# Retention scores as three float32r products from split q and k, with the low halves placed over the spent rotation buffer

A Trainium2 kernel in raw Bass, reviewed for correctness before it was run.

## The reference

~~~python
import numpy as np
import jax
import jax.numpy as jnp
def _softmax(x, axis=-1):
    return jax.nn.softmax(x, axis=axis)
def _gelu(x):
    return jax.nn.gelu(x, approximate=True)
def _silu(x):
    return jax.nn.silu(x)
def _sigmoid(x):
    return jax.nn.sigmoid(x)
def _layernorm(x, axis=-1, eps=1e-05):
    m = jnp.mean(x, axis=axis, keepdims=True)
    v = jnp.var(x, axis=axis, keepdims=True)
    return (x - m) / jnp.sqrt(v + eps)
def _scatter_add(tgt, idx, src, axis=0):
    return tgt.at[idx].add(src)
def _segment_sum(src, seg, n):
    return jax.ops.segment_sum(src, seg, n)
kernel_name = 'mk_prb_d1_jaxref_r8_591e25'
def setup_inputs(seed: int=0):
    np.random.seed(seed)
    _w = jnp.asarray
    def _L0_attn_setup():
        import jax, jax.numpy as jnp
        import numpy as np
        EPS = 1e-05
        def xpos_rotate(x, offset=0, conjugate=False):
            b, s, h, dh = x.shape
            expoent = jnp.arange(0, dh, 2, dtype=jnp.float32) / dh
            angle = 10.0 ** (-4.0 * expoent)
            if conjugate:
                angle = -angle
            pos = jnp.arange(offset, s + offset, dtype=jnp.float32)
            nangle = pos[:, None] * angle[None, :]
            sin = jnp.sin(nangle)[None, :, None, :]
            cos = jnp.cos(nangle)[None, :, None, :]
            x0 = x[..., 0::2]
            x1 = x[..., 1::2]
            rot = jnp.stack([x0 * cos - x1 * sin, x0 * sin + x1 * cos], axis=-1)
            return rot.reshape(b, s, h, dh)
        def decay_mask(nseq, scale):
            idx = jnp.arange(nseq)
            diff = idx[:, None] - idx[None, :]
            mask = (diff >= 0).astype(scale.dtype)
            diff_c = jnp.maximum(diff, 0).astype(scale.dtype)
            logd = diff_c[None, :, :] * jnp.log(scale)[:, None, None]
            return jnp.exp(logd) * mask[None, :, :]
        def group_norm(R, gamma, beta, nheads):
            b, s, d = R.shape
            dh = d // nheads
            Rg = R.reshape(b, s, nheads, dh)
            mu = jnp.mean(Rg, axis=-1, keepdims=True)
            var = jnp.var(Rg, axis=-1, keepdims=True)
            Rn = (Rg - mu) * jax.lax.rsqrt(var + EPS)
            Rn = Rn * gamma.reshape(1, 1, nheads, dh) + beta.reshape(1, 1, nheads, dh)
            return Rn.reshape(b, s, d)
        key = jax.random.key(seed)
        ks = jax.random.split(key, 7)
        b, s, d, h = (2, 256, 128, 16)
        dh = d // h
        x = jax.random.normal(ks[0], (b, s, d), dtype=jnp.float32)
        std_qkv = float(np.sqrt(2.0 / (dh + d)))
        std_o = float(np.sqrt(2.0 / (d + d)))
        WQ = jax.random.normal(ks[1], (h, dh, d), dtype=jnp.float32) * std_qkv
        WK = jax.random.normal(ks[2], (h, dh, d), dtype=jnp.float32) * std_qkv
        WV = jax.random.normal(ks[3], (h, dh, d), dtype=jnp.float32) * std_qkv
        WO = jax.random.normal(ks[4], (d, d), dtype=jnp.float32) * std_o
        gamma = jnp.ones((d,), dtype=jnp.float32)
        beta = jnp.zeros((d,), dtype=jnp.float32)
        return {'x': x, 'WQ': WQ, 'WK': WK, 'WV': WV, 'WO': WO, 'gamma': gamma, 'beta': beta}
    _L0_attn_in = _L0_attn_setup()
    def _L0_ffn_setup():
        import jax, jax.numpy as jnp
        import numpy as np
        D_MODEL = 128
        D_HIDDEN = 512
        NUM_EXPERT = 8
        TOP_K = 2
        B, N = (1, 1024)
        def _expert_mlp(x, W1, b1, W2, b2, W3, b3):
            h = jax.nn.gelu(jnp.einsum('bnd,dh->bnh', x, W1) + b1, approximate=False)
            h = jax.nn.gelu(jnp.einsum('bnh,hk->bnk', h, W2) + b2, approximate=False)
            return jnp.einsum('bnh,hd->bnd', h, W3) + b3
        key = jax.random.key(seed)
        ks = jax.random.split(key, 8)
        s1 = 1.0 / np.sqrt(D_MODEL)
        s2 = 1.0 / np.sqrt(D_HIDDEN)
        return {'x': jax.random.normal(ks[0], (B, N, D_MODEL), jnp.float32), 'expert_tokens': jax.random.normal(ks[1], (NUM_EXPERT, D_MODEL), jnp.float32), 'W1': jax.random.normal(ks[2], (NUM_EXPERT, D_MODEL, D_HIDDEN), jnp.float32) * s1, 'b1': jnp.zeros((NUM_EXPERT, D_HIDDEN), jnp.float32), 'W2': jax.random.normal(ks[3], (NUM_EXPERT, D_HIDDEN, D_HIDDEN), jnp.float32) * s2, 'b2': jnp.zeros((NUM_EXPERT, D_HIDDEN), jnp.float32), 'W3': jax.random.normal(ks[4], (NUM_EXPERT, D_HIDDEN, D_MODEL), jnp.float32) * s2, 'b3': jnp.zeros((NUM_EXPERT, D_MODEL), jnp.float32)}
    _L0_ffn_in = _L0_ffn_setup()
    _d = {'L0_attn_x': _L0_attn_in['x'], 'L0_attn_WQ': _L0_attn_in['WQ'], 'L0_attn_WK': _L0_attn_in['WK'], 'L0_attn_WV': _L0_attn_in['WV'], 'L0_attn_WO': _L0_attn_in['WO'], 'L0_attn_gamma': _L0_attn_in['gamma'], 'L0_attn_beta': _L0_attn_in['beta'], 'L0_ffn_expert_tokens': _L0_ffn_in['expert_tokens'], 'L0_ffn_W1': _L0_ffn_in['W1'], 'L0_ffn_b1': _L0_ffn_in['b1'], 'L0_ffn_W2': _L0_ffn_in['W2'], 'L0_ffn_b2': _L0_ffn_in['b2'], 'L0_ffn_W3': _L0_ffn_in['W3'], 'L0_ffn_b3': _L0_ffn_in['b3']}
    _x0 = _d['L0_attn_x']
    _d['L0_attn_x'] = jax.random.normal(jax.random.fold_in(jax.random.key(seed), 1), (8, 256, 128), dtype=_x0.dtype)
    del _x0
    return _d
def reference(L0_attn_x, L0_attn_WQ, L0_attn_WK, L0_attn_WV, L0_attn_WO, L0_attn_gamma, L0_attn_beta, L0_ffn_expert_tokens, L0_ffn_W1, L0_ffn_b1, L0_ffn_W2, L0_ffn_b2, L0_ffn_W3, L0_ffn_b3):
    def _L0_attn_ref(x, WQ, WK, WV, WO, gamma, beta):
        import jax, jax.numpy as jnp
        import numpy as np
        EPS = 1e-05
        def xpos_rotate(x, offset=0, conjugate=False):
            b, s, h, dh = x.shape
            expoent = jnp.arange(0, dh, 2, dtype=jnp.float32) / dh
            angle = 10.0 ** (-4.0 * expoent)
            if conjugate:
                angle = -angle
            pos = jnp.arange(offset, s + offset, dtype=jnp.float32)
            nangle = pos[:, None] * angle[None, :]
            sin = jnp.sin(nangle)[None, :, None, :]
            cos = jnp.cos(nangle)[None, :, None, :]
            x0 = x[..., 0::2]
            x1 = x[..., 1::2]
            rot = jnp.stack([x0 * cos - x1 * sin, x0 * sin + x1 * cos], axis=-1)
            return rot.reshape(b, s, h, dh)
        def decay_mask(nseq, scale):
            idx = jnp.arange(nseq)
            diff = idx[:, None] - idx[None, :]
            mask = (diff >= 0).astype(scale.dtype)
            diff_c = jnp.maximum(diff, 0).astype(scale.dtype)
            logd = diff_c[None, :, :] * jnp.log(scale)[:, None, None]
            return jnp.exp(logd) * mask[None, :, :]
        def group_norm(R, gamma, beta, nheads):
            b, s, d = R.shape
            dh = d // nheads
            Rg = R.reshape(b, s, nheads, dh)
            mu = jnp.mean(Rg, axis=-1, keepdims=True)
            var = jnp.var(Rg, axis=-1, keepdims=True)
            Rn = (Rg - mu) * jax.lax.rsqrt(var + EPS)
            Rn = Rn * gamma.reshape(1, 1, nheads, dh) + beta.reshape(1, 1, nheads, dh)
            return Rn.reshape(b, s, d)
        b, s, d = x.shape
        h, dh, _ = WQ.shape
        Q = jnp.einsum('bsd,hud->bshu', x, WQ)
        K = jnp.einsum('bsd,hud->bshu', x, WK)
        V = jnp.einsum('bsd,hud->bshu', x, WV)
        Q = xpos_rotate(Q)
        K = xpos_rotate(K)
        QK = jnp.einsum('bihd,bjhd->bhij', Q, K)
        scale = 1.0 - 2.0 ** (-5.0 - jnp.arange(h, dtype=jnp.float32))
        D = decay_mask(s, scale)
        QKD = QK * D[None]
        R = jnp.einsum('bhij,bjhd->bihd', QKD, V)
        R = R.reshape(b, s, d)
        R = group_norm(R, gamma, beta, h)
        y = R @ WO
        return y
    def _L0_ffn_ref(x, expert_tokens, W1, b1, W2, b2, W3, b3):
        import jax, jax.numpy as jnp
        import numpy as np
        D_MODEL = 128
        D_HIDDEN = 512
        NUM_EXPERT = 8
        TOP_K = 2
        B, N = (1, 1024)
        def _expert_mlp(x, W1, b1, W2, b2, W3, b3):
            h = jax.nn.gelu(jnp.einsum('bnd,dh->bnh', x, W1) + b1, approximate=False)
            h = jax.nn.gelu(jnp.einsum('bnh,hk->bnk', h, W2) + b2, approximate=False)
            return jnp.einsum('bnh,hd->bnd', h, W3) + b3
        scores = jnp.einsum('bnd,ed->bne', x, expert_tokens)
        _, topk_idx = jax.lax.top_k(scores, TOP_K)
        outputs = jnp.zeros_like(x)
        num_expert = W1.shape[0]
        for i in range(num_expert):
            w = jnp.mean((topk_idx == i).astype(x.dtype), axis=-1, keepdims=True)
            y = _expert_mlp(x, W1[i], b1[i], W2[i], b2[i], W3[i], b3[i])
            outputs = outputs + y * w
        return outputs
    x = L0_attn_x
    xn = _layernorm(x, axis=-1)
    x = x + _L0_attn_ref(xn, L0_attn_WQ, L0_attn_WK, L0_attn_WV, L0_attn_WO, L0_attn_gamma, L0_attn_beta) + _L0_ffn_ref(xn, L0_ffn_expert_tokens, L0_ffn_W1, L0_ffn_b1, L0_ffn_W2, L0_ffn_b2, L0_ffn_W3, L0_ffn_b3)
    return x
_drawn_inputs = setup_inputs
def setup_inputs(seed=0):
    import zlib
    import numpy as np
    out = dict(_drawn_inputs(seed))
    spreads = {'L0_attn_gamma': (1.0, 0.2),
     'L0_attn_beta': (0.0, 0.1),
     'L0_ffn_b1': (0.0, 0.392),
     'L0_ffn_b2': (0.0, 0.1),
     'L0_ffn_b3': (0.0, 0.1)}
    factors = {}
    for name, (base, spread) in spreads.items():
        noise = np.random.default_rng([zlib.crc32(name.encode()), seed]).standard_normal(out[name].shape)
        drawn = base * np.exp(spread * noise) if base else spread * noise
        out[name] = jnp.asarray(drawn.astype(out[name].dtype))
    for name, factor in factors.items():
        out[name] = (out[name] * factor).astype(out[name].dtype)
    return out
~~~

## The kernel before

This version passed the check below.

Parts that the change does not touch are left out, as marked.

~~~python
import numpy as np
import concourse.bass as bass
from concourse import mybir
F32 = mybir.dt.float32
F32R = mybir.dt.float32r
BF16 = mybir.dt.bfloat16
F16 = mybir.dt.float16
I32 = mybir.dt.int32
U32 = mybir.dt.uint32
ALU = mybir.AluOpType
ACT = mybir.ActivationFunctionType
AX = mybir.AxisListType
NTOK, D, HID, NEXP = 2048, 128, 512, 8
NB, SEQ, NHEAD = 8, 256, 16
NPAIR, NONE = 16, 7
NT = 2 * NPAIR + NONE
NTP = 40
KINDS = "PPPPSPPSPPSPPSPPSPPPPSS"
NS = len(KINDS)
SLOTS, PLACE = [], []
for kind in KINDS:
    n, ones = len(PLACE), KINDS[:len(SLOTS)].count("S")
# ... lines 23 to 28 left out
W_N = 1160
STEPS = 4
RING = (0, 1, 2, 4, 5)
GN = 14
C_ID, C_MASK, C_BLK, C_CEN = 0, 128, 256, 384
C_TAB = 512
C_P = 1536
C_IT = 1537
C_K = 1577
C_L = 1593
C_SP = 1657
C_SR = 1658
C_W = 1659
C_T = 1667
C_B = 1683
C_CM = 1687
C_N = 1815
B_IO, B_TRI, B_ONE = 0, 128, 256
B_N = 384
W_Q, W_K, W_V, W_O, W_E, W_G = 0, 128, 256, 384, 512, 520
W_A = 522
# ... lines 50 to 83 left out
def moe_retention_kernel(nc, x, wts, wa, w2, cf, cb, out):
    def at(name, cols, dt, off, parts=128):
        return nc.alloc_sbuf_tensor_at(name, [parts, cols], dt, offset=off)
    room, place = [16512], {}
    def sb(name, cols, dt=F32):
        place[name] = room[0]
        t_ = at(name, cols, dt, room[0])
        room[0] += (cols * (2 if dt in (BF16, F16) else 4) + 31) // 32 * 32
        assert room[0] <= 229368, name
        return t_
    w2h = [sb(f"w2h{i}", 2048, F32R) for i in range(3)]
    w2l = [sb(f"w2l{i}", 2048, F32R) for i in range(3)]
    raw = [at(f"raw{i}", 2048, F32, place[f"w2l{i}"]) for i in range(3)]
    was = [sb(f"wa{i}", W_N) for i in range(5)]
    xg = [sb(f"xg{i}", 128) for i in range(8)]
    xs = [sb(f"xs{i}", 128) for i in range(2)]
    xfh, xfl = ([sb(f"xf{n}{i}", 256, F32R) for i in range(2)] for n in "hl")
    w1h, w1l = ([sb(f"w1{n}{i}", 512, F32R) for i in range(2)] for n in "hl")
    g1 = sb("g1", 1024)
    h1h = [sb(f"h1h{i}", 1024, F32R) for i in range(2)]
    h1l = [sb(f"h1l{i}", 1024, F32R) for i in range(2)]
    h2 = [sb(f"h2{i}", 1024) for i in range(2)]
    hs = [sb(f"hs{i}", 512) for i in range(2)]
    g2 = sb("g2", 512)
    ys = [sb(f"ys{i}", 128) for i in range(8)]
    ident = sb("ident", 128)
    gidx, sidx = sb("gidx", NTP, U32), sb("sidx", NTP, U32)
    exi = sb("exi", 1, I32)
    cs, tab, wt = sb("cs", 384), sb("tab", 1024), sb("wt", W_A)
    small, cbs = sb("small", C_CM - C_P), sb("cbs", B_N, F16)
    vsb = sb("vsb", 2048)
    qk, qs = sb("qk", 4096), sb("qs", 4096)
    qx = [sb(f"qx{i}", 1024) for i in range(2)]
    pt = [sb(f"pt{i}", 512) for i in range(4)]
    vm = [sb(f"vm{i}", 640) for i in range(2)]
    kt, smt, ec = sb("kt", 128), sb("smt", 128), sb("ec", 8)
    rt, sq, rn, ob = sb("rt", 256), sb("sq", 256), sb("rn", 256), sb("ob", 256)
    vr, hv, yn, tn = (sb(n, 32) for n in ("vr", "hv", "yn", "tn"))
    mv, st, rstd, nb, eps = sb("mv", 32), sb("st", 96), sb("rstd", 16), sb("nb", 16), sb("eps", 2)
    xn = at("xn", 2048, F32, place["w2l2"])
    cbf = at("cbf", B_N, F32, place["w2l1"])
    xrt = at("xrt", 2048, F32, place["w2h0"])
    cen = at("cen", 128, F32, place["w2h1"])
    xnt = at("xnt", 2048, F32, place["h1l0"])
    oh = [at(f"oh{i}", 1024, F16, place["h1h0"] + 2048 * i) for i in range(4)]
    bt = at("bt", 32 * NTP, F16, place["h20"])
    pio, tio = at("pio", 1024, F16, place["h21"]), at("tio", 16 * NTP, F16, place["h21"] + 2048)
    o = [place["h20"] + 2560]
    def scratch(name, cols, dt=F32):
        t_ = at(name, cols, dt, o[0])
        o[0] += (cols * (2 if dt in (BF16, F16) else 4) + 31) // 32 * 32
        return t_
    prod = scratch("prod", 256)
    past, sel = scratch("past", 16), scratch("sel", 1)
    assert o[0] <= place["g2"]
    o[0] = place["g1"]
    sc, s0, s1, eq, cm = (scratch(n, 128) for n in ("sc", "s0", "s1", "eq", "cm"))
    pick = scratch("pick", 256)
    assert o[0] <= place["h1h0"]
    o[0] = place["g2"]
    mx = scratch("mx", 16)
    msk = scratch("msk", 128, F16)
# ... lines 146 to 149 left out
    tbe = scratch("tbe", NTP)
    assert o[0] <= place["ys0"]
    ps = [nc.alloc_psum_tensor(f"ps{i}", [128, 512], F32) for i in range(8)]
    xnd = nc.dram_tensor("xnd", (NTOK, D), F32, kind="Internal").ap()
    cmask, cblk, ccen = (cs[:, 128 * i:128 * i + 128] for i in range(3))
    pcol = small[:, C_P - C_P:C_P - C_P + 1]
    iot = small[:, C_IT - C_P:C_IT - C_P + NTP]
    half_end = small[0:NS, C_SP - C_P:C_SP - C_P + 1]
    back_end = small[0:NS, C_SR - C_P:C_SR - C_P + 1]
    k128 = small[:, C_K - C_P:C_K - C_P + 16]
    lm8 = small[:, C_L - C_P:C_L - C_P + 64]
    tok = small[:, C_T - C_P:C_T - C_P + 16]
    wgt = small[:, C_W - C_P:C_W - C_P + 8]
    own = small[:, C_B - C_P:C_B - C_P + 4]
    b_io, b_tri, b_one = (cbs[:, 128 * i:128 * i + 128] for i in range(3))
    S = nc.alloc_semaphore
    V, A, G, T, P = nc.vector, nc.scalar, nc.gpsimd, nc.tensor, nc.sync
    r3 = lambda ap, a, b: ap.rearrange("p (a b) -> p a b", a=a, b=b)
    mm = lambda o_, l, r, s=True, p=True: T.matmul(o_, l, r, start=s, stop=p, skip_group_check=True)
    d_x, d_g, d_w2, d_wa, d_qs = ([S(f"d_{n}{i}") for i in range(k)] for n, k in
                            (("x", 4), ("g", 8), ("w2", 3), ("wa", 5), ("qs", 4)))
    d_small, d_id, d_we, d_cen, d_wt, d_tab, d_cs, d_cb, d_xn, d_out, d_s = (
        S(f"d_{n}") for n in ("small", "id", "we", "cen", "wt", "tab", "cs", "cb", "xn", "out", "s"))
    v_eps, v_ec, v_bn, v_mv, v_rs, v_nb, v_xn, v_cb, v_disp, v_bt, v_oh = (
        S(f"v_{n}") for n in ("eps", "ec", "bn", "mv", "rs", "nb", "xn", "cb", "disp", "bt", "oh"))
    v_t, v_rot, v_p, v_smt, v_gn, v_rn = (S(f"v_{n}") for n in ("t", "rot", "p", "smt", "gn", "rn"))
    v_h1l, v_w2l, v_ys, v_xl, v_w1l = (S(f"v_{n}") for n in ("h1l", "w2l", "ys", "xl", "w1l"))
    a_sd, a_xn, a_ev, a_qx, a_kt, a_vm, a_rt, a_sq, a_an, a_y = (
        S(f"a_{n}") for n in ("sd", "xn", "ev", "qx", "kt", "vm", "rt", "sq", "an", "y"))
    a_xf, a_g1, a_h1h, a_h2, a_w2h, a_w1h, a_b3 = (S(f"a_{n}") for n in ("xf", "g1", "h1h", "h2", "w2h", "w1h", "b3"))
    g_vz, g_exp = S("g_vz"), S("g_exp")
    t_ec, t_u, t_sc, t_cnt, t_tb = (S(f"t_{n}") for n in ("ec", "u", "sc", "cnt", "tb"))
    t_kt, t_s, t_qk, t_av, t_cross, t_cen, t_back, t_y = (
        S(f"t_{n}") for n in ("kt", "s", "qk", "av", "cross", "cen", "back", "y"))
    t_gT, t_l1, t_l2, t_l3 = (S(f"t_{n}") for n in ("gT", "l1", "l2", "l3"))
    mvv = mv[:].rearrange("p (t k) -> p t k", k=2)
    psd = ps[3][:, 256:392]
    xt = x.rearrange("(t p) d -> p t d", p=128)
    xv = xn[:].rearrange("p (t d) -> p t d", d=128)
    ov = out.rearrange("(b p c) d -> b p c d", p=128, c=2)
    first = lambda i: SLOTS[i][0]
    last = lambda i: SLOTS[i][-1]
    wid = lambda i: 128 * len(SLOTS[i])
    ones_to = [sum(len(ts) == 1 for ts in SLOTS[:i]) for i in range(NS)]
    split = lambda i: i > 0 and len(SLOTS[i]) == 2
    split_to = [sum(split(j) for j in range(i + 1)) for i in range(NS)]
    slot_of = {t: i for i, ts in enumerate(SLOTS) for t in ts}
    TWO = [i for i in range(NS) if len(SLOTS[i]) == 2 or i in (4, 7, 10, 13, 16)]
    steps_of = {i: [2 * TWO.index(i) + 1, 2 * TWO.index(i) + 2] if i in TWO else [] for i in range(NS)}
    parts = lambda i: (steps_of[i][:1], steps_of[i][1:]) if len(SLOTS[i]) == 2 else (steps_of[i], [])
    gap = lambda i, h: parts(i)[h]
    def scored(f):
        b, k = divmod(f, STEPS)
        return [("sc", 8 * b + 2 * k + g) for g in range(4)] if b < NB and k in (0, 2) else []
    order = scored(0) + [("xt", 0), ("l1", 0), ("l1", 1), ("l2", 0), ("xt", 1)] + [("l1", t) for t in SLOTS[1]]
    order += [("xt", 2), ("l2", 1)] + scored(2)
# ... lines 206 to 215 left out
    big = {u: n for n, u in enumerate(order)}
    ring = lambda u: ps[RING[big[u] % 5]]
    def emptied(u):
        kind, t = u
        if kind == "sc":
            return ev_sem(t)
        if kind == "xt":
            return (v_xl, split_to[t]) if split(t) else (a_xf, t + 1)
        if kind == "l1":
            return a_g1, t + 1
        return a_h2, t + 1
    UNITS = [("r", 0), ("r", 1), ("r", 2), ("r", 3), ("x", 0), ("x", 1), ("q", 0), ("v", 0), ("k", 0), ("x", 2), ("q", 1),
             ("k", 1), ("v", 1), ("x", 3), ("q", 2), ("k", 2), ("v", 2), ("q", 3), ("k", 3), ("v", 3)]
    unit = {u: n for n, u in enumerate(UNITS)}
    UBANK = (0, 1, 2, 4, 5, 6, 7)
    ubank = lambda u: ps[UBANK[unit[u] % 7]]
    all_units = len(UNITS)
    ev_sem = lambda n: (v_p, n + 1)
    adds = []
    for i in range(NS):
        if i >= 2:
            adds.append(("s", i - 2))
        adds += [("y", f // STEPS - 2) for f in steps_of[i] if f % STEPS == 0 and 2 <= f // STEPS < NB + 2]
    adds += [("s", NS - 2), ("s", NS - 1)]
    added, total = {}, 0
    for u in adds:
        n = 16 * len(SLOTS[u[1]]) if u[0] == "s" else 16
        added[u] = (total, total + n)
        total += n
    D_MSK, D_POS, D_DST, D_IDX, D_ALL = 12, 18, 33, 35, 37
    def sync():
        def expert(i):
            return nc.sync.value_load(exi[i:i + 1, 0:1], min_val=0, max_val=NEXP - 1)
        def load_small(i, e):
            if i >= 5:
                P.wait_ge(v_ys, last(i - 5) + 1)
            P.dma_start(r3(was[i % 5][:], 4, W_N // 4),
                        wa[bass.ds(e, 1)].rearrange("e p (c k) -> (e p) c k", c=4)).then_inc(d_wa[i % 5], 16)
        def load_second(i, e):
            if i >= 3:
                P.wait_ge(t_l2, last(i - 3) + 1)
            P.dma_start(r3(raw[i % 3][:], 4, 512),
                        w2[bass.ds(e, 1)].rearrange("e (c p) k -> p (e c) k", p=128)).then_inc(d_w2[i % 3], 16)
        def swap(j):
            P.wait_ge(a_ev, unit["k", j] + 1)
            c = slice(1024 * j, 1024 * j + 1024)
            for h in range(2):
                P.dma_start(qs[h:128:2, c], qk[1 - h:128:2, c]).then_inc(d_qs[j], 16)
        for i in range(4):
            P.dma_start(xv[:, 4 * i:4 * i + 4, :], xt[:, 4 * i:4 * i + 4, :]).then_inc(d_x[i], 16)
        P.dma_start(small[:], cf[:, C_P:C_CM]).then_inc(d_small, 16)
        P.dma_start(cbf[:], cb).then_inc(d_cb, 16)
        P.dma_start(wt[:, 0:W_E], wts[:, 0:W_E]).then_inc(d_wt, 16)
# ... lines 269 to 271 left out
        for half in range(2):
            P.wait_ge(a_xn, 6 + 8 * half)
            ts = slice(8 * half, 8 * half + 8)
            P.dma_start(xnd.rearrange("(t p) d -> p t d", p=128)[:, ts, :], xv[:, ts, :]).then_inc(d_xn, 16)
        swap(0)
# ... lines 277 to 301 left out
            load_second(i, e)
    def scalar():
        def sqrt_x(h):
            A.wait_ge(v_mv, 2 * h + 2)
            A.activation(rstd[:, 8 * h:8 * h + 8], mvv[:, 8 * h:8 * h + 8, 1], ACT.Sqrt, bias=eps[:, 0:1]).then_inc(a_sd, 1)
        def norm_x(t):
            if t in (1, 8):
                A.wait_ge(v_nb, t // 8 + 1)
            if t % 4 == 0 or t == 1:
                A.wait_ge(t_u, unit["r", t // 4] + 1)
            c = slice(128 * t, 128 * t + 128)
            A.activation(xn[:, c], xn[:, c], ACT.Identity, bias=nb[:, t:t + 1], scale=rstd[:, t:t + 1]).then_inc(a_xn, 1)
        def empty(u):
            kind, j = u
            A.wait_ge(t_u, unit[u] + 1)
            if kind in ("r", "x", "v"):
                A.copy({"r": xrt, "x": xnt, "v": vsb}[kind][:, 512 * j:512 * j + 512], ubank(u)[:]).then_inc(a_ev, 1)
            else:
                n = 0 if kind == "q" else 256
                A.copy(r3(qk[:, 1024 * j:1024 * j + 1024], 2, 512)[:, :, n:n + 256], r3(ubank(u)[:], 2, 256)).then_inc(a_ev, 1)
        def spread_q(b):
            A.wait_ge(v_rot, b + 1)
            if b >= 2:
                A.wait_ge(t_qk, 8 * (b - 1))
            for m in range(4):
                e = A.activation(r3(qx[b % 2][:], 2, 512)[:, :, 128 * m:128 * m + 128],
                                 r3(qk[:, 512 * b:512 * b + 256], 2, 128), ACT.Copy, scale=own[:, m:m + 1])
            e.then_inc(a_qx, 1)
        def half_b3(i):
            A.wait_ge(d_wa[i % 5], 16 * (i // 5 + 1))
            b3 = was[i % 5][:, W_B3:W_B3 + 128]
            A.activation(b3, b3, ACT.Copy, scale=0.5).then_inc(a_b3, 1)
        def unpack_v(b):
            if b:
                A.wait_ge(t_av, 8 * b)
            else:
                A.wait_ge(g_vz, 2)
                A.wait_ge(a_ev, all_units)
            for c in range(2):
                e = A.copy(vm[c][:].rearrange("p (g m u) -> p g m u", g=4, m=4)[:, :, :, 0:8],
                           vsb[:, 256 * b + 128 * c:256 * b + 128 * c + 128].rearrange("p (g m u) -> p g m u", g=4, m=4))
            e.then_inc(a_vm, 1)
        def copy_kt(b):
            A.wait_ge(t_kt, b + 1)
            if b:
                A.wait_ge(t_s, b)
            A.copy(kt[:], ps[7][:, 256:384]).then_inc(a_kt, 1)
        def copy_rt(b):
            A.wait_ge(t_av, 8 * b + 8)
            if b + 1 < NB:
                A.wait_ge(t_kt, b + 2)
            if b:
                A.wait_ge(t_cen, b)
            A.copy(rt[:], ps[7][:, 0:256]).then_inc(a_rt, 1)
        def square(b):
            A.wait_ge(t_cen, b + 1)
# ... lines 358 to 363 left out
        def copy_y(b):
            A.wait_ge(t_y, b + 1)
            if b:
                A.wait_ge(d_s, added["y", b - 1][1])
            A.copy(ob[:], ps[6][:, 0:256]).then_inc(a_y, 1)
        def step(f):
            b, k = divmod(f, STEPS)
            before, here = 1 <= b <= NB, b < NB
            if k == 0:
                if before:
                    copy_rt(b - 1)
                if here:
                    copy_kt(b)
                    unpack_v(b)
            if k == 1 and before:
                square(b - 1)
            if k == 3 and before:
                affine(b - 1)
            if k == 0 and 2 <= b < NB + 2:
                copy_y(b - 2)
            if k == 2 and b + 1 < NB:
                spread_q(b + 1)
        def w2_high(i):
            A.wait_ge(d_w2[i % 3], 16 * (i // 3 + 1))
            if i >= 3:
                A.wait_ge(t_l2, last(i - 3) + 1)
            A.copy(w2h[i % 3][:], raw[i % 3][:]).then_inc(a_w2h, 1)
        def copy_xf(i):
            n = wid(i)
            A.wait_ge(t_gT, last(i) + 1)
            if i >= 2:
                A.wait_ge(t_l1, last(i - 2) + 1)
            bank = ring(("xt", i))
            if i == 0:
                A.copy(xs[0][:], bank[:, 0:128])
                A.copy(xs[1][:], bank[:, 128:256]).then_inc(a_xf, 1)
            else:
                A.copy((xfh if n == 256 else xs)[i % 2][:], bank[:, 0:n]).then_inc(a_xf, 1)
        def w1_high(i):
            A.wait_ge(d_wa[i % 5], 16 * (i // 5 + 1))
            if i >= 2:
                A.wait_ge(t_l1, last(i - 2) + 1)
            A.copy(w1h[i % 2][:], was[i % 5][:, W_1:W_1 + 512]).then_inc(a_w1h, 1)
        def gelu1(t):
            i = slot_of[t]
# ... lines 409 to 428 left out
        def h1_high(t):
# ... lines 430 to 432 left out
            if i >= 2:
                A.wait_ge(t_l2, last(i - 2) + 1)
            A.copy(h1h[i % 2][:, cols], g1[:, cols]).then_inc(a_h1h, 1)
        def gelu2(t):
            i = slot_of[t]
# ... lines 438 to 508 left out
    def vector():
# ... lines 510 to 520 left out
        def best(k):
# ... lines 522 to 530 left out
            dstep(V.tensor_tensor(eqv, pd3 if k == 0 else scv, per_t(mx[:]), ALU.is_equal))
            V.wait_ge(d_small, 16)
            chained()
            dstep(V.tensor_tensor(eqv, eqv, per_e(wgt), ALU.mult))
# ... lines 535 to 557 left out
        def slots_of_tokens():
# ... lines 559 to 563 left out
            chained()
            dstep(V.tensor_scalar(far[:], far[:], -128.0, 128.0 * (NT - 1), ALU.mult, ALU.add))
            dstep(V.tensor_tensor(s1v, r3(psd[:, 0:128], 16, 8), per_e(lim[:]), ALU.is_ge))
            chained()
            dstep(V.tensor_tensor(s1v, s1v, per_e(far[:]), ALU.mult))
            dstep(V.scalar_tensor_tensor(s0v, per_e(pc[:, 0:8]), 256.0, r3(psd[:, 0:128], 16, 8), ALU.mult, ALU.add))
            chained()
            dstep(V.tensor_tensor(s0[:], s0[:], s1[:], ALU.add))
            chained()
            dstep(V.tensor_tensor(r3(prod[:], 2, 128), r3(pick[:], 2, 128),
                                  s0[:].unsqueeze(1).to_broadcast([128, 2, 128]), ALU.mult))
            chained()
            dstep(V.tensor_reduce(dst[:], r3(prod[:], 32, 8), AX.X, ALU.add))
            chained()
            dstep(V.tensor_copy(dsi[:], dst[:]))
# ... lines 579 to 584 left out
        def tile_rows(j):
            if j == 0:
                V.wait_ge(v_disp, D_DST)
            rows = r3(bt[:, 16 * NTP * j:16 * NTP * (j + 1)], NTP, 16)
            V.tensor_tensor(rows, r3(tio[:], NTP, 16), dtf[:, 16 * j:16 * j + 16].unsqueeze(1).to_broadcast([128, NTP, 16]),
                            ALU.is_equal).then_inc(v_bt, 1)
            V.wait_ge(v_bt, 2 * j + 1)
            V.tensor_tensor(rows, rows, tok16[:, 0:16].unsqueeze(1).to_broadcast([128, NTP, 16]), ALU.mult).then_inc(v_bt, 1)
        def one_hots(q):
            V.wait_ge(v_disp, D_DST)
            V.tensor_tensor(r3(oh[q][:], 128, 8), r3(pio[:], 128, 8),
                            dpf[:, 8 * q:8 * q + 8].unsqueeze(1).to_broadcast([128, 128, 8]),
                            ALU.is_equal).then_inc(v_oh, 1)
        def wide_counts():
            V.wait_ge(d_small, 16)
            V.tensor_copy(tok16[:, 0:16], tok).then_inc(v_cb, 1)
            V.tensor_copy(r3(tio[:], NTP, 16), iot.unsqueeze(2).to_broadcast([128, NTP, 16])).then_inc(v_cb, 1)
            V.tensor_copy(r3(pio[:], 128, 8), cbf[:, 0:128].unsqueeze(2).to_broadcast([128, 128, 8])).then_inc(v_cb, 1)
        def index_lists():
            V.wait_ge(t_tb, 1)
            dstep(V.tensor_scalar(tbg[:], psd[:, 0:NTP], -1.0, 0.0, ALU.add, ALU.max))
            chained()
            dstep(V.tensor_copy(gidx[:], tbg[:]))
            dstep(V.tensor_scalar(tbe[:], psd[:, 0:NTP], 0.0, 4096.0, ALU.is_equal, ALU.mult))
            chained()
            dstep(V.tensor_tensor(sidx[:], tbe[:], tbg[:], ALU.add))
# ... lines 611 to 619 left out
        def scales(h):
            hs = slice(8 * h, 8 * h + 8)
            V.wait_ge(a_sd, h + 1)
            V.reciprocal(rstd[:, hs], rstd[:, hs]).then_inc(v_rs, 1)
            V.wait_ge(v_rs, h + 1)
            V.scalar_tensor_tensor(nb[:, hs], mvv[:, hs, 0], -1.0, rstd[:, hs], ALU.mult, ALU.mult).then_inc(v_nb, 1)
        def norm_x(t):
            V.wait_ge(t_u, unit["r", t // 4] + 1)
            c = slice(128 * t, 128 * t + 128)
            V.tensor_scalar(xn[:, c], xn[:, c], mv[:, 2 * t:2 * t + 1], rstd[:, t:t + 1], ALU.subtract,
                            ALU.mult).then_inc(v_xn, 1)
        def rotate_begin(b):
            w = slice(512 * b, 512 * b + 512)
            V.wait_ge(d_qs[b // 2], 32)
            V.wait_ge(d_tab, 16)
            V.tensor_tensor(qk[:, w], qk[:, w], tab[:, 0:512], ALU.mult).then_inc(v_t, 1)
        def rotate_end(b):
            w = slice(512 * b, 512 * b + 512)
            V.tensor_tensor(qs[:, w], qs[:, w], tab[:, 512:1024], ALU.mult).then_inc(v_t, 1)
            V.wait_ge(v_t, 2 * b + 2)
            V.tensor_tensor(qk[:, w], qk[:, w], qs[:, w], ALU.add).then_inc(v_rot, 1)
        def rotate(b):
            rotate_begin(b)
            rotate_end(b)
        def evac(n):
            V.wait_ge(t_qk, n + 1)
            if n >= 4:
                V.wait_ge(t_av, n - 3)
            V.wait_ge(d_cs, 16)
            V.tensor_tensor(r3(pt[n % 4][:], 4, 128), r3(ring(("sc", n))[:], 4, 128),
                            cmask.unsqueeze(1).to_broadcast([128, 4, 128]), ALU.mult).then_inc(v_p, 1)
        def mask_s(b):
            V.wait_ge(t_s, b + 1)
            if b:
                V.wait_ge(t_cross, b)
            V.tensor_tensor(smt[:], ps[7][:, 384:512], cblk, ALU.mult).then_inc(v_smt, 1)
        def norm(b):
            V.wait_ge(a_sq, b + 1)
            if b:
                V.wait_ge(v_rn, b)
            V.tensor_reduce(vr[:], r3(sq[:], 32, 8), AX.X, ALU.add).then_inc(v_gn, 1)
            V.wait_ge(v_gn, GN * b + 1)
            V.tensor_scalar(hv[:], vr[:], -0.0625, -0.5e-5, ALU.mult, ALU.add).then_inc(v_gn, 1)
            V.tensor_scalar(vr[:], vr[:], 0.125, 1e-5, ALU.mult, ALU.add).then_inc(v_gn, 1)
            V.wait_ge(v_gn, GN * b + 3)
            V.tensor_scalar(tn[:].bitcast(I32), vr[:].bitcast(I32), 1, None, ALU.logical_shift_right).then_inc(v_gn, 1)
            V.wait_ge(v_gn, GN * b + 4)
            V.tensor_scalar(yn[:].bitcast(I32), tn[:].bitcast(I32), -1, 1597463007, ALU.mult, ALU.add).then_inc(v_gn, 1)
            for k in range(3):
                V.wait_ge(v_gn, GN * b + 3 * k + 5)
                V.tensor_tensor(tn[:], yn[:], yn[:], ALU.mult).then_inc(v_gn, 1)
                V.wait_ge(v_gn, GN * b + 3 * k + 6)
                V.tensor_tensor(tn[:], tn[:], hv[:], ALU.mult).then_inc(v_gn, 1)
                V.wait_ge(v_gn, GN * b + 3 * k + 7)
                V.scalar_tensor_tensor(yn[:], tn[:], 1.5, yn[:], ALU.add, ALU.mult).then_inc(v_gn, 1)
            V.wait_ge(v_gn, GN * (b + 1))
            if b:
                V.wait_ge(t_back, b)
            V.tensor_tensor(r3(rn[:], 32, 8), r3(ps[6][:, 0:256], 32, 8), yn[:].unsqueeze(2).to_broadcast([128, 32, 8]),
                            ALU.mult).then_inc(v_rn, 1)
        def step(f):
            b, k = divmod(f, STEPS)
            if k == 1 and b < NB:
                mask_s(b)
            if k in (0, 2) and b < NB:
                for n in range(8 * b + 2 * k, 8 * b + 2 * k + 4):
                    evac(n)
            if k == 1 and 1 <= b <= NB:
                norm(b - 1)
            if k == 3 and b + 2 < NB:
                rotate(b + 2)
        def h1_low(t):
            i = slot_of[t]
            cols = slice(512 * (t - first(i)), 512 * (t - first(i)) + 512)
            V.wait_ge(a_h1h, 2 * split_to[i] - 1 + t - first(i))
            if i >= 2:
                V.wait_ge(t_l2, last(i - 2) + 1)
            V.tensor_tensor(h1l[i % 2][:, cols], g1[:, cols], h1h[i % 2][:, cols], ALU.subtract).then_inc(v_h1l, 1)
        def w2_low(i, half):
            cols = slice(1024 * half, 1024 * half + 1024)
            V.wait_ge(a_w2h, split_to[i])
            V.tensor_tensor(w2l[i % 3][:, cols], raw[i % 3][:, cols], w2h[i % 3][:, cols].bitcast(F32),
                            ALU.subtract).then_inc(v_w2l, 1)
        def w1_low(i):
            V.wait_ge(a_w1h, split_to[i])
            if i >= 2:
                V.wait_ge(t_l1, last(i - 2) + 1)
            V.tensor_tensor(w1l[i % 2][:], was[i % 5][:, W_1:W_1 + 512], w1h[i % 2][:].bitcast(F32),
                            ALU.subtract).then_inc(v_w1l, 1)
        def x_low(i):
            V.wait_ge(a_xf, i + 1)
            if i >= 2:
                V.wait_ge(t_l1, last(i - 2) + 1)
            V.tensor_tensor(xfl[i % 2][:], ring(("xt", i))[:, 0:256], xfh[i % 2][:].bitcast(F32),
                            ALU.subtract).then_inc(v_xl, 1)
        def out3(t):
            i = slot_of[t]
# ... lines 717 to 720 left out
            V.wait_ge(a_b3, i + 1)
            V.scalar_tensor_tensor(ys[t % 8][:], ps[3][:, half:half + 128], 0.5, was[i % 5][:, W_B3:W_B3 + 128], ALU.mult,
                                   ALU.add).then_inc(v_ys, 1)
        V.memset(eps[:], 1e-5).then_inc(v_eps, 1)
# ... lines 725 to 763 left out
        for i in range(1, NS):
            if i >= 2:
                for t in SLOTS[i - 2]:
                    out3(t)
            if i + 2 < NS and split(i + 2):
                x_low(i + 2)
                w1_low(i + 2)
            after = SLOTS[i + 1] if i + 1 < NS and split(i + 1) else ()
            for t in after:
                h1_low(t)
# ... lines 774 to 780 left out
    def gpsimd():
        def expert_of_slot():
            G.memset(past[0:NS], 0.0).then_inc(g_exp, 1)
            G.wait_ge(g_exp, 1)
            G.wait_ge(d_small, 16)
            G.wait_ge(v_disp, D_POS)
            G.tensor_scalar(past[0:NS, 0:7], pc[0:NS, 1:8], half_end, None, ALU.is_le).then_inc(g_exp, 1)
# ... lines 788 to 793 left out
            G.wait_ge(g_exp, 7)
            G.tensor_scalar(past[0:NS, 0:1], past[0:NS, 0:1], past[0:NS, 8:9], sel[0:NS], ALU.subtract, ALU.mult).then_inc(g_exp, 1)
            G.wait_ge(g_exp, 8)
            G.tensor_scalar(exi[0:NS], past[0:NS, 0:1], past[0:NS, 8:9], None, ALU.add).then_inc(g_exp, 1)
# ... lines 798 to 845 left out
    def tensor():
# ... lines 847 to 850 left out
        def keep_running(n):
            mm(ps[7][:, 0:n], vm[0][:, 0:128], vm[0][:, 0:n])
        def centre_experts():
            T.wait_ge(d_we, 16)
            T.wait_ge(d_cen, 16)
            mm(ps[7][:, 0:8], cen[:], wt[:, W_E:W_E + 8]).then_inc(t_ec, 1)
        def transpose_raw(g):
            if g == 0:
                T.wait_ge(d_id, 16)
            bank = empty_bank(("r", g))
            T.wait_ge(d_x[g], 16)
            for t in range(4 * g, 4 * g + 4):
                e = T.transpose(bank[:, 128 * (t % 4):128 * (t % 4) + 128], xn[:, 128 * t:128 * t + 128], ident[:])
            e.then_inc(t_u, 1)
        def transpose_x(g):
            bank = empty_bank(("x", g))
            if g == 0:
                T.wait_ge(v_xn, 2)
            T.wait_ge(a_xn, 4 * g + 2)
            for t in range(4 * g, 4 * g + 4):
                e = T.transpose(bank[:, 128 * (t % 4):128 * (t % 4) + 128], xn[:, 128 * t:128 * t + 128], ident[:])
            e.then_inc(t_u, 1)
        def expert_scores(g):
# ... lines 874 to 876 left out
            for t in range(4 * g, 4 * g + 4):
                e = mm(psd[:, 8 * t:8 * t + 8], xrt[:, 128 * t:128 * t + 128], ec[:])
            if g == 3:
                e.then_inc(t_sc, 1)
        def project(kind, j):
            bank = empty_bank((kind, j))
            T.wait_ge(a_ev, unit["x", j] + 1)
            if kind == "q" and j == 0:
                T.wait_ge(d_wt, 16)
            w = W_Q if kind == "q" else W_K
            mm(bank[:], wt[:, w:w + 128], xnt[:, 512 * j:512 * j + 512]).then_inc(t_u, 1)
        def project_v(j):
            bank = empty_bank(("v", j))
            for k in range(4):
                e = mm(bank[:, 128 * k:128 * k + 128], xnt[:, 512 * j + 128 * k:512 * j + 128 * k + 128],
                       wt[:, W_V:W_V + 128])
            e.then_inc(t_u, 1)
        def count_slots():
            mv3 = r3(msk[:], 16, 8)
            T.wait_ge(v_disp, D_MSK)
            T.wait_ge(v_cb, 1)
            mm(psd[:, 0:128], b_tri, msk[:], True, False)
            for t in range(16):
                e = mm(r3(psd[:, 8 * (t + 1):136], 16 - t, 8), b_one, mv3[:, t:t + 1, :].to_broadcast([128, 16 - t, 8]),
                       False, t == 15)
            e.then_inc(t_cnt, 1)
        def place_tokens(q):
            T.wait_ge(v_bt, 2 if q < 2 else 4)
            T.wait_ge(v_oh, q + 1)
            for i in range(8 * q, 8 * q + 8):
                e = mm(psd[:, 0:NTP], r3(oh[q][:], 128, 8)[:, :, i % 8], r3(bt[:, 16 * NTP * (i // 16):16 * NTP * (i // 16 + 1)], NTP, 16)[:, :, i % 16], i == 0,
                       i == 31)
            if q == 3:
                e.then_inc(t_tb, 1)
        def k_trans(b):
            T.wait_ge(v_rot, b + 1)
            if b == 0:
                T.wait_ge(a_ev, all_units)
            T.transpose(ps[7][:, 256:384], qk[:, 512 * b + 256:512 * b + 384], ident[:]).then_inc(t_kt, 1)
        def s_mat(b):
            T.wait_ge(a_kt, b + 1)
            mm(ps[7][:, 384:512], kt[:], vsb[:, 256 * b:256 * b + 128]).then_inc(t_s, 1)
        def score(b, c):
            T.wait_ge(a_qx, b + 1)
            k0 = 512 * b + 256 + 128 * c
            for g in range(4):
                bank = free_bank(("sc", 8 * b + 4 * c + g))
                rows = slice(32 * g, 32 * g + 32)
                mm(bank[:], qk[rows, k0:k0 + 128], qx[b % 2][rows, 512 * c:512 * c + 512]).then_inc(t_qk, 1)
        def cross(b):
            T.wait_ge(v_smt, b + 1)
            mm(ps[7][:, 128:256], smt[:], qk[:, 512 * b + 128:512 * b + 256], True, False).then_inc(t_cross, 1)
        def av(b, c):
            T.wait_ge(a_vm, b + 1)
            if b and c == 0:
                T.wait_ge(a_rt, b)
            for m in range(4):
                for g in range(4):
                    n = 8 * b + 4 * c + g
                    if m == 0:
                        T.wait_ge(*ev_sem(n))
                    e = mm(ps[7][32 * g:32 * g + 32, 128 * c:128 * c + 128],
                           vm[c][:, 160 * g + 32 * m:160 * g + 32 * m + 32],
                           pt[n % 4][:, 128 * m:128 * m + 128], c == 0 and m == 0, m == 3)
                    if m == 3:
                        e.then_inc(t_av, 1)
        def centre(b):
            T.wait_ge(a_rt, b + 1)
            if b:
                T.wait_ge(a_y, b)
            for c in range(2):
                e = mm(ps[6][:, 128 * c:128 * c + 128], rt[:, 128 * c:128 * c + 128], ccen)
            e.then_inc(t_cen, 1)
        def back(b):
            T.wait_ge(v_rn, b + 1)
            for c in range(2):
                e = T.transpose(ps[6][:, 256 + 128 * c:384 + 128 * c], rn[:, 128 * c:128 * c + 128], ident[:])
            e.then_inc(t_back, 1)
        def w_out(b):
            T.wait_ge(a_an, b + 1)
            for c in range(2):
                e = mm(ps[6][:, 128 * c:128 * c + 128], sq[:, c:256:2], wt[:, W_O:W_O + 128])
            e.then_inc(t_y, 1)
        def step(f):
            b, k = divmod(f, STEPS)
            before, here = 1 <= b <= NB, b < NB
            if k == 0:
                if here:
                    k_trans(b)
                    score(b, 0)
                if 2 <= b < NB + 2:
                    w_out(b - 2)
            elif k == 1:
# ... lines 970 to 972 left out
                if before:
                    centre(b - 1)
            elif k == 2 and here:
                score(b, 1)
            elif k == 3:
# ... lines 978 to 980 left out
                if before:
                    back(b - 1)
        def free_bank(u):
            n = big[u]
            if n >= 5:
                T.wait_ge(*emptied(order[n - 5]))
            return ring(u)
        def trans_x(i):
            bank = free_bank(("xt", i))
            for t in SLOTS[i]:
                T.wait_ge(d_g[t % 8], 16 * (t // 8 + 1))
                half = 128 * (t - first(i))
                T.transpose(bank[:, half:half + 128], xg[t % 8][:], ident[:]).then_inc(t_gT, 1)
        def layer1(t):
            i = slot_of[t]
            n = wid(i)
            if split(i):
                T.wait_ge(v_xl, split_to[i])
                T.wait_ge(v_w1l, split_to[i])
            else:
                T.wait_ge(a_xf, i + 1)
                T.wait_ge(d_wa[i % 5], 16 * (i // 5 + 1))
            bank = free_bank(("l1", t))
            for k in range(512 // n):
                out_ = bank[:, n * k:n * k + n]
# ... lines 1006 to 1145 left out
def kernel(**inputs):
# ... lines 1147 to 1165 left out
    aps = {k: nc.dram_tensor(f"in_{k}", v.shape, mybir.dt.from_np(v.dtype), kind="ExternalInput").ap()
           for k, v in arrays.items()}
    out = nc.dram_tensor("out_0", (NTOK, D), F32, kind="ExternalOutput").ap()
# ... lines 1169 to 1172 left out
~~~

## The change

The change replaces the fp32 score matmuls of batches 1 to 7 by three float32r matmuls that accumulate in one bank: low k by high q, high k by low q, high k by high q. ScalarE writes the rounded halves `kh` and `qxh` in `spread_q`, and VectorE writes the remainders `kl` and `qxl` in the new `qk_low`, signalled by `v_ql`. Batch 0 keeps the fp32 product through `qx0`, so the start of the pipeline does not wait for the split. To save SBUF, `qxl` lies over the columns of `qs` that the rotations of batches 0 to 3 have finished with.

~~~diff
--- before.py
+++ after.py
@@ -112,9 +112,12 @@
     cs, tab, wt = sb("cs", 384), sb("tab", 1024), sb("wt", W_A)
     small, cbs = sb("small", C_CM - C_P), sb("cbs", B_N, F16)
     vsb = sb("vsb", 2048)
     qk, qs = sb("qk", 4096), sb("qs", 4096)
-    qx = [sb(f"qx{i}", 1024) for i in range(2)]
+    qxh = [sb(f"qxh{i}", 1024, F32R) for i in range(2)]
+    qxl = [at(f"qxl{i}", 1024, F32R, place["qs"] + 4096 * (1 - i)) for i in range(2)]
+    kh, kl = ([sb(f"k{n}{i}", 256, F32R) for i in range(2)] for n in "hl")
+    qx0 = at("qx0", 1024, F32, place["qxh0"])
     pt = [sb(f"pt{i}", 512) for i in range(4)]
     vm = [sb(f"vm{i}", 640) for i in range(2)]
     kt, smt, ec = sb("kt", 128), sb("smt", 128), sb("ec", 8)
     rt, sq, rn, ob = sb("rt", 256), sb("sq", 256), sb("rn", 256), sb("ob", 256)
@@ -171,9 +174,9 @@
     d_small, d_id, d_we, d_cen, d_wt, d_tab, d_cs, d_cb, d_xn, d_out, d_s = (
         S(f"d_{n}") for n in ("small", "id", "we", "cen", "wt", "tab", "cs", "cb", "xn", "out", "s"))
     v_eps, v_ec, v_bn, v_mv, v_rs, v_nb, v_xn, v_cb, v_disp, v_bt, v_oh = (
         S(f"v_{n}") for n in ("eps", "ec", "bn", "mv", "rs", "nb", "xn", "cb", "disp", "bt", "oh"))
-    v_t, v_rot, v_p, v_smt, v_gn, v_rn = (S(f"v_{n}") for n in ("t", "rot", "p", "smt", "gn", "rn"))
+    v_t, v_rot, v_ql, v_p, v_smt, v_gn, v_rn = (S(f"v_{n}") for n in ("t", "rot", "ql", "p", "smt", "gn", "rn"))
     v_h1l, v_w2l, v_ys, v_xl, v_w1l = (S(f"v_{n}") for n in ("h1l", "w2l", "ys", "xl", "w1l"))
     a_sd, a_xn, a_ev, a_qx, a_kt, a_vm, a_rt, a_sq, a_an, a_y = (
         S(f"a_{n}") for n in ("sd", "xn", "ev", "qx", "kt", "vm", "rt", "sq", "an", "y"))
     a_xf, a_g1, a_h1h, a_h2, a_w2h, a_w1h, a_b3 = (S(f"a_{n}") for n in ("xf", "g1", "h1h", "h2", "w2h", "w1h", "b3"))
@@ -322,10 +325,12 @@
         def spread_q(b):
             A.wait_ge(v_rot, b + 1)
             if b >= 2:
                 A.wait_ge(t_qk, 8 * (b - 1))
+            if b:
+                A.copy(kh[b % 2][:], qk[:, 512 * b + 256:512 * b + 512])
             for m in range(4):
-                e = A.activation(r3(qx[b % 2][:], 2, 512)[:, :, 128 * m:128 * m + 128],
+                e = A.activation(r3((qxh[b % 2] if b else qx0)[:], 2, 512)[:, :, 128 * m:128 * m + 128],
                                  r3(qk[:, 512 * b:512 * b + 256], 2, 128), ACT.Copy, scale=own[:, m:m + 1])
             e.then_inc(a_qx, 1)
         def half_b3(i):
             A.wait_ge(d_wa[i % 5], 16 * (i // 5 + 1))
@@ -640,8 +645,22 @@
             V.tensor_tensor(qk[:, w], qk[:, w], qs[:, w], ALU.add).then_inc(v_rot, 1)
         def rotate(b):
             rotate_begin(b)
             rotate_end(b)
+        def qk_low(b):
+            V.wait_ge(a_qx, b + 1)
+            if b <= 2:
+                V.wait_ge(v_rot, b + 2)
+            if b >= 2:
+                V.wait_ge(t_qk, 8 * (b - 1))
+            else:
+                V.wait_ge(d_small, 16)
+            V.tensor_tensor(kl[b % 2][:], qk[:, 512 * b + 256:512 * b + 512], kh[b % 2][:].bitcast(F32), ALU.subtract)
+            for m in range(4):
+                cols = lambda a: r3(a, 2, 512)[:, :, 128 * m:128 * m + 128]
+                e = V.scalar_tensor_tensor(cols(qxl[b % 2][:]), r3(qk[:, 512 * b:512 * b + 256], 2, 128), own[:, m:m + 1],
+                                           cols(qxh[b % 2][:].bitcast(F32)), ALU.mult, ALU.subtract)
+            e.then_inc(v_ql, 1)
         def evac(n):
             V.wait_ge(t_qk, n + 1)
             if n >= 4:
                 V.wait_ge(t_av, n - 3)
@@ -687,8 +706,10 @@
             if k == 1 and 1 <= b <= NB:
                 norm(b - 1)
             if k == 3 and b + 2 < NB:
                 rotate(b + 2)
+            if k == 3 and b + 1 < NB:
+                qk_low(b + 1)
         def h1_low(t):
             i = slot_of[t]
             cols = slice(512 * (t - first(i)), 512 * (t - first(i)) + 512)
             V.wait_ge(a_h1h, 2 * split_to[i] - 1 + t - first(i))
@@ -916,14 +937,25 @@
         def s_mat(b):
             T.wait_ge(a_kt, b + 1)
             mm(ps[7][:, 384:512], kt[:], vsb[:, 256 * b:256 * b + 128]).then_inc(t_s, 1)
         def score(b, c):
-            T.wait_ge(a_qx, b + 1)
+            if b:
+                T.wait_ge(v_ql, b)
+            else:
+                T.wait_ge(a_qx, 1)
             k0 = 512 * b + 256 + 128 * c
-            for g in range(4):
-                bank = free_bank(("sc", 8 * b + 4 * c + g))
-                rows = slice(32 * g, 32 * g + 32)
-                mm(bank[:], qk[rows, k0:k0 + 128], qx[b % 2][rows, 512 * c:512 * c + 512]).then_inc(t_qk, 1)
+            ks, qs_ = slice(128 * c, 128 * c + 128), slice(512 * c, 512 * c + 512)
+            three = ((kl, qxh), (kh, qxl), (kh, qxh))
+            for n in range(3 if b else 1):
+                for g in range(4):
+                    bank = free_bank(("sc", 8 * b + 4 * c + g))
+                    rows = slice(32 * g, 32 * g + 32)
+                    if b:
+                        e = mm(bank[:], three[n][0][b % 2][rows, ks], three[n][1][b % 2][rows, qs_], n == 0, n == 2)
+                    else:
+                        e = mm(bank[:], qk[rows, k0:k0 + 128], qx0[rows, qs_])
+                    if n == (2 if b else 0):
+                        e.then_inc(t_qk, 1)
         def cross(b):
             T.wait_ge(v_smt, b + 1)
             mm(ps[7][:, 128:256], smt[:], qk[:, 512 * b + 128:512 * b + 256], True, False).then_inc(t_cross, 1)
         def av(b, c):
~~~

## The check

The check is the build for the chip, then a run in the instruction-level simulator with its race detector on. The run must end, and the outputs must be finite and agree with the reference within bounds. The ways it can end:

A. it passes
B. a data race: two accesses to the same memory (SBUF, PSUM or DRAM) that nothing orders, a PSUM bank conflict among them
C. a semaphore race: a wait that different increments can meet, or an increment or clear that is not ordered with a wait and can change what the wait sees
D. deadlock or hang: instructions wait on each other for ever, whether the build finds the cycle, the simulator stops, or the run times out
E. NaN or inf turns up in an output or on the way
F. wrong values: finite, but they differ from the reference by more than the check allows
G. a read of memory that was never written or still holds another tile's data, or an access out of bounds
H. the build refuses the kernel: no space, an operand or instruction that the hardware rules do not allow, or a check of the builder such as low-precision accumulation
I. the chip stops the program with an error

## The review, before the run

**Space.** Summing the `sb` calls from 16512, the old layout ends at 223968. `qxh` replaces `qx` at the same size. `kh` and `kl` add four times 1024 bytes, which gives 228064, under the assert at 229368. `qxl` and `qx0` allocate nothing new.

**`qxl` over `qs`.**
- `qxl1` covers `qs` columns 0 to 1023 (batches 0 and 1). `qxl0` covers columns 1024 to 2047 (batches 2 and 3).
- `qk_low(1)` waits `v_rot` >= 3 and `qk_low(2)` waits `v_rot` >= 4. Every rotation that reads the overwritten columns is therefore complete.
- The swap DMAs into those columns were waited for by `V.wait_ge(d_qs[b // 2], 32)` before the rotations.
- Both `v_rot` values are reached, because `rotate(b + 2)` stands just before `qk_low(b + 1)` in the same step. Batches 4 to 7 use columns from 2048 on.

**`qx0` over `qxh0`.** The first write to `qxh0` is `spread_q(2)`, behind `t_qk` >= 8, so both halves of `score(0)` are finished.

**Reuse of the two-deep buffers.**
- `spread_q(b)` writes `kh` and `qxh` after `t_qk` >= 8(b-1), which means the scores of b-2 are complete.
- Those scores waited `v_ql`, so the VectorE reads in `qk_low(b-2)` are ordered too.
- `qk_low(b)` repeats the same wait before it writes `kl` and `qxl`.
- Its reads of `qk`, `kh` and `qxh` follow `a_qx` >= b+1. ScalarE raised that after its own `v_rot` wait.
- The `kl` subtraction and three of the four `qxl` writes carry no increment. The last one does, on the same in-order engine, as `spread_q` and `unpack_v` already do on ScalarE.

**Counts.** `v_ql` rises once per batch from 1 to 7, and `score(b)` waits for b. `t_qk` still rises four times per call, from batch 1 on in pass n == 2 only, so `evac` and all the 8(b-1) waits keep their meaning.

**PSUM.**
- The three passes repeat `free_bank` for the same unit, which repeats a wait already met.
- The four g units sit in four different ring banks, and start is set only on n == 0, so no group clears another's bits.
- The Trainium skill (PSUM page) warns of different row tiles writing one bank at once. Here each row tile g writes its own bank within a call, and a bank's next use waits on `emptied`.

**Operand rules.** All three pairs are float32r on both sides, and every operand is written through an F32R tensor. The same skill page notes that float32r matmuls force the full column group. M is 128, so that costs nothing. The 32-row slices were already used in fp32. Float32r on 32 rows is new in the code shown, and a small risk of refusal remains.

**Indices and numerics.** `ks` and `qs_` match the old `k0` and 512c slices. The four m writes cover all 1024 columns. `qxl` is q·own − `qxh`, in the right operand order. The dropped low-by-low term is negligible, and expert selection does not use these scores.

**Deadlock: the place that deserves least trust.**
- TensorE at step 4b now needs VectorE's step 4b−1 in the same slot i = 2b−1.
- VectorE reaches that only after `x_low(i + 2)`, `w1_low(i + 2)` and `h1_low` of slot i+1.
- TensorE must therefore issue `trans_x(i + 2)` and `layer1` of slot i+1 before that score. ScalarE must do its matching copies before `copy_y(b - 2)`, since `w_out` follows `score` in TensorE's step.
- Slots 7 and 13 are the tight ones, because single slots put both steps into one gap.
- The visible start of `order` puts `xt 2` and layer 1 of slot 1 before `scored(2)`. If later slots keep that pattern, the new wait closes no cycle. The rest of `order` and the engine loops are not shown.
- `qk_low` itself waits on ScalarE's step 4b−2, one step older. `norm` already waits on ScalarE's same step.

Chances: A 74, B 5, C 1, D 10, E 1, F 3, G 1, H 4, I 1.

Forecast: A

## The result

The version passed the check.

## An earlier try

An earlier version of this change failed with a data race:

~~~text
RaceCondition: Single-core race (core 0)
WRITE(qxl0_113) without proper synchronization with prior op READ(qs_110) which is DVE instruction #163, but this WRITE is only synchronized with DVE instructions through #162.
Prior Instruction I-1948 : DVE TensorTensor wait:S[v_t]>=8 out=[dt.float32@qk_109_set+1536:[[4096, 128], [1, 512]]] in=[dt.float32@qk_109_set+1536:[[4096, 128], [1, 512]], dt.float32@qs_110_set+1536:[[4096, 128], [1, 512]]] op=AluOpType.add  update:S[v_rot]++1
Current Instruction I-1952 : DVE TensorScalarPtr out=[dt.float32r@qxl0_113_set:[[1024, 128], [512, 2], [1, 128]]] in=[dt.float32@qk_109_set+1024:[[4096, 128], [1, 256]], dt.float32@small_106_set+147:[[151, 128], [1, 1]], dt.float32@qxh0_111_set:[[1024, 128], [512, 2], [1, 128]]] op0=AluOpType.mult reverse0=False op1=AluOpType.subtract reverse1=False apply_transpose=False is_tensor_scalar_addr=False is_scalar_tensor_tensor=True is_tensor_tensor_scan=False negate_second_output=False 
Prior Instruction Traceback:
  File
~~~

From that version to this one:

~~~diff
--- before.py
+++ after.py
@@ -642,18 +642,20 @@
             w = slice(512 * b, 512 * b + 512)
             V.tensor_tensor(qs[:, w], qs[:, w], tab[:, 512:1024], ALU.mult).then_inc(v_t, 1)
             V.wait_ge(v_t, 2 * b + 2)
             V.tensor_tensor(qk[:, w], qk[:, w], qs[:, w], ALU.add).then_inc(v_rot, 1)
         def rotate(b):
             rotate_begin(b)
             rotate_end(b)
         def qk_low(b):
             V.wait_ge(a_qx, b + 1)
+            if b <= 2:
+                V.wait_ge(v_rot, b + 2)
             if b >= 2:
                 V.wait_ge(t_qk, 8 * (b - 1))
             else:
                 V.wait_ge(d_small, 16)
             V.tensor_tensor(kl[b % 2][:], qk[:, 512 * b + 256:512 * b + 512], kh[b % 2][:].bitcast(F32), ALU.subtract)
             for m in range(4):
                 cols = lambda a: r3(a, 2, 512)[:, :, 128 * m:128 * m + 128]
                 e = V.scalar_tensor_tensor(cols(qxl[b % 2][:]), r3(qk[:, 512 * b:512 * b + 256], 2, 128), own[:, m:m + 1],
                                            cols(qxh[b % 2][:].bitcast(F32)), ALU.mult, ALU.subtract)
~~~

## Why

**The rotation buffer, which the earlier try decides.** `qxl[i]` sits at `place["qs"] + 4096 * (1 - i)`. So `qxl1` covers `qs` columns 0 to 1023 (batches 0 and 1), and `qxl0` covers 1024 to 2047 (batches 2 and 3).

In VectorE's step, `rotate(b + 2)` comes just before `qk_low(b + 1)`. Thus `qk_low(2)` directly follows `rotate(3)`.

The earlier report names exactly that pair. The prior read is at `qs_110_set+1536`, that is 512 · 3, with `S[v_t]>=8`, that is 2 · 3 + 2: the last add of `rotate(3)`. The write reads `qk_109_set+1024`, so it belongs to batch 2. Its scalar at +147 equals C_B − C_P, so m is 0. It writes `qxl0` columns 0–127 and 512–639, which are `qs` columns 1024–1151 and 1536–1663. The second run belongs to batch 3.

The wait `a_qx` >= 3 carries only ScalarE's own `v_rot` >= 3. That covers rotations 0 to 2, not rotation 3. Both instructions are on VectorE, and the detector did not accept program order.

The only difference to this version is:

`if b <= 2: V.wait_ge(v_rot, b + 2)`

At b = 2 it asks for 4, which the add of `rotate(3)` supplies. At b = 1 the columns need only `v_rot` >= 2, which `a_qx` >= 2 already carries, so that wait is stronger than needed. This agrees with the earlier try reporting nothing at `qk_low(1)`. From b = 3 on, the same columns are reused, and nothing in the code shown lowers `v_rot`.

Two slips would have broken this. A wait of b + 1 would leave the race at b = 2. Placing `qk_low` before `rotate` would make VectorE wait on an increment of its own later instruction. Neither was run.

**Two-deep operands.** `spread_q(b)` and `qk_low(b)` both wait `t_qk` >= 8(b−1) for b >= 2. By then both halves of `score(b-2)` are complete. For b >= 3 that score itself waited on `v_ql`, so VectorE's reads of `kh` and `qxh` are complete too. For b = 2 the same wait protects `qx0`, which shares bytes with `qxh0`.

For its operands, `score(b)` waits on `v_ql` >= b alone for b >= 1. That is enough, because `qk_low(b)` waited `a_qx` >= b + 1. The detector lets one increment on the last VectorE instruction cover the earlier ones: its text counts an engine's instructions as "through #162".

**Counts and banks.** Each score call still raises `t_qk` four times, from batch 1 on in pass 2. The pass loop is outermost, so four banks are open before the first increment. The ring has five, and where a call's four units stand in a row, as `scored` returns them, the bank wait for g = 3 names a unit two places before this call's first unit. No bank wait then depends on the call's own scores. With three ring banks it would hang (not run). Start is set only on n == 0, and each row tile has its own bank within a call.

**Space.** The allocations end at 228064, against 229368. A separate `qxl` would add 8192 bytes and fail the assert, which is why the overlay exists.

**Not settled.** The pass shows that the engine loops close no cycle and that the float32r error fits the bounds. It does not show by how much, nor whether any wait other than the added one is needed.

## On a chip

The pass rests on the simulator's model of float32r products over 32-row slices; nothing shown gives the rounding of float32r on silicon, so the numeric margin there is open. The Trainium skill's PSUM page warns that different row tiles writing one bank × quadrant at once can collide or give wrong sums; by the code each row tile has its own bank within a call, and a bank's next use waits on `emptied`, but no chip run is shown.

## The review in hindsight

The forecast was right. The step that decided it is "`qk_low(1)` waits `v_rot` >= 3 and `qk_low(2)` waits `v_rot` >= 4", together with noting that `rotate(b + 2)` stands just before `qk_low(b + 1)`, so the waits can be met. That is the place where the earlier try raced.

There is one small flaw. The review treated both waits alike and did not ask what order would remain without them. `a_qx` >= b + 1 carries `v_rot` >= b + 1. That is enough at b = 1 and one rotation short at b = 2, so of these two waits it is the second that the overlay needs.

It gave least trust to a deadlock across engine loops, parts of which are left out above. That was a fair reserve, and the run closed it. It also did not say why opening four banks before the first `t_qk` increment is safe; the ring of five and the position of `order[n - 5]` answer that.

## What to carry to other kernels

When a new buffer is laid over an old one, list the last reader and the last writer of every byte range and find the wait that covers each by number, even when both accesses are on the same engine: the race detector refused a write that followed a read on VectorE with no wait covering that read. A wait carried through another engine may stop one trip short, so compute its value for each trip. When an accumulation loop is turned so that the passes are outermost, count how many banks are open before the first completion increment.
